# A change to a kernel

A Trainium2 kernel in raw Bass. Each change is traced through the code before it is run; then its result is given, and at the end why.

## The inputs

From the reference program:

~~~python
kernel_name = 'mk_vit_tower_cls_d2_tok_img1024_r4_8c9fb9'
~~~

The reference program's inputs, by name, type and shape:

~~~text
x: float32 [64, 3, 96, 96]
cls_tok: float32 [1, 1, 256]
L0_tok_W: float32 [256, 768]
L0_tok_b: float32 [256]
L0_tok_cls_token: float32 [1, 1, 256]
L0_tok_pos_embedding: float32 [1, 37, 256]
L0_attn_Wq: float32 [256, 256]
L0_attn_Wk: float32 [256, 256]
L0_attn_Wv: float32 [256, 256]
L0_attn_Wo: float32 [256, 256]
L0_ffn_Wr: float32 [256, 8]
L0_ffn_br: float32 [8]
L0_ffn_W1: float32 [8, 256, 1024]
L0_ffn_b1: float32 [8, 1024]
L0_ffn_W2: float32 [8, 1024, 256]
L0_ffn_b2: float32 [8, 256]
L1_attn_Wq: float32 [256, 256]
L1_attn_Wk: float32 [256, 256]
L1_attn_Wv: float32 [256, 256]
L1_attn_Wgamma: float32 [256, 16]
L1_attn_Wf: float32 [256, 16]
L1_attn_Wg1: float32 [256, 16]
L1_attn_Wg2: float32 [16, 256]
L1_attn_Wo: float32 [256, 256]
L1_attn_norm_w: float32 [256]
L1_ffn_W1: float32 [1024, 256]
L1_ffn_b1: float32 [1024]
L1_ffn_W2: float32 [256, 1024]
L1_ffn_b2: float32 [256]
~~~

## The kernel

This version passes the check below. Parts that the changes do not touch are left out, as marked.

~~~python
from contextlib import ExitStack, contextmanager
from itertools import count
import numpy as np
import concourse.bass as bass
from concourse import mybir
F32 = mybir.dt.float32
F32R = mybir.dt.float32r
BF16 = mybir.dt.bfloat16
ALU = mybir.AluOpType
ACT = mybir.ActivationFunctionType
AX = mybir.AxisListType
P = 128
IMAGES = 64
SEQ = 38
PATCHES = SEQ - 2
D = 256
HALVES = D // P
# ... lines 18 to 21 left out
HD = D // HEADS
# ... lines 23 to 27 left out
CHUNKS = 8
CB = IMAGES // CHUNKS
CT = CB * SEQ
CP = CB * PATCHES
IP = CB // 2
# ... lines 33 to 58 left out
def layer_norm_turn(nc, bank, RES, STD, MV, XN, XH, XL, ident, name, loads=(), splits=(),
# ... lines 60 to 63 left out
    with stage(nc, name + "_var", name + "_std", name + "_inv", name + "_normed", name + "_turned",
# ... lines 65 to 74 left out
        if splits or pool_work:
            @block.gpsimd
            def _(pool):
                if pool_first:
                    pool_first(w_lo)
                for n, (raw, hi, lo) in enumerate(splits):
                    pool.wait_ge(w_hi, n + 1)
                    nc.gpsimd.tensor_tensor(lo, raw, hi.bitcast(F32), ALU.subtract).then_inc(w_lo, 1)
# ... lines 83 to 85 left out
        def _(dve):
# ... lines 87 to 90 left out
            def low_part(t):
                dve.wait_ge(hi_ready, t + 1)
                nc.vector.tensor_tensor(
                    xl[:, :, t * P:(t + 1) * P], bank[t % 4][:, 0:D].rearrange("p (m t) -> p m t", m=HALVES),
                    xh[:, :, t * P:(t + 1) * P].bitcast(F32), ALU.subtract).then_inc(lo_ready, 1)
            for t in range(TILES):
# ... lines 97 to 101 left out
                nc.vector.tensor_scalar(XN[:, t % 4, :], RES[:, t, :], MV[:, t, 0:1], STD[:, 2, t:t + 1],
                                        ALU.subtract, ALU.mult).then_inc(normed, 1)
# ... lines 104 to 108 left out
        def _(act):
            act.wait_ge(var_ready, 1)
            nc.scalar.activation(STD[:, 1, :], STD[:, 0, :], ACT.Sqrt).then_inc(std_ready, 1)
            for t in range(TILES):
                act.wait_ge(turned, t + 1)
                nc.scalar.activation(xh[:, :, t * P:(t + 1) * P],
                                     bank[t % 4][:, 0:D].rearrange("p (m t) -> p m t", m=HALVES),
                                     ACT.Copy).then_inc(hi_ready, 1)
# ... lines 117 to 120 left out
                if 0 <= t - first < len(splits):
                    raw, hi, lo = splits[t - first]
                    nc.scalar.activation(hi, raw, ACT.Copy).then_inc(w_hi, 1)
# ... lines 124 to 133 left out
def split_weights(nc, name, pairs):
    with stage(nc, name + "_hi", name + "_lo") as (block, hi_ready, lo_ready):
        @block.scalar
        def _(act):
            for raw, hi, lo in pairs:
                nc.scalar.activation(hi, raw, ACT.Copy).then_inc(hi_ready, 1)
        @block.vector
        def _(dve):
            for n, (raw, hi, lo) in enumerate(pairs):
                dve.wait_ge(hi_ready, n + 1)
                nc.vector.tensor_tensor(lo, raw, hi.bitcast(F32), ALU.subtract).then_inc(lo_ready, 1)
class ResidualTurn:
# ... lines 146 to 148 left out
        self.nc, self.bank, self.ident = nc, bank, ident
# ... lines 150 to 160 left out
    def multiply(self, pe, t):
# ... lines 162 to 164 left out
        ts = slice(t * P, (t + 1) * P)
        passes = [x for k in range(HALVES) for x in split_products(
            self.xh[:, k, ts], self.xl[:, k, ts], self.wh[:, k, :], self.wl[:, k, :])]
# ... lines 168 to 196 left out
    def normalise(self, pool, t):
# ... lines 198 to 200 left out
        self.nc.gpsimd.tensor_scalar(self.XN[:, t % 4, :], self.RES[:, t, :], self.MV[:, t, 0:1],
                                     self.STD[:, 2, t:t + 1], ALU.subtract, ALU.mult).then_inc(self.normed, 1)
    def high(self, act, t):
        act.wait_ge(self.turned, t + 1)
        self.nc.scalar.activation(self.xh[:, :, t * P:(t + 1) * P],
                                  self.turn_bank(t).rearrange("p (m t) -> p m t", m=HALVES),
                                  ACT.Copy).then_inc(self.hi_ready, 1)
    def low(self, dve, t):
        dve.wait_ge(self.hi_ready, t + 1)
        ts = slice(t * P, (t + 1) * P)
        self.nc.vector.tensor_tensor(self.xl[:, :, ts], self.turn_bank(t).rearrange("p (m t) -> p m t", m=HALVES),
                                     self.xh[:, :, ts].bitcast(F32), ALU.subtract).then_inc(self.lo_ready, 1)
TURN_SEMAPHORES = ("product", "sum", "bn", "mv", "std", "inv", "normed", "turned", "x_hi", "x_lo")
def add_product_and_stats(nc, bank, RES, BN, MV, OH, OL, wh, wl, name, pool_work=None):
# ... lines 215 to 246 left out
def build_tower(nc, ins, out):
    with ExitStack() as whole:
# ... lines 249 to 252 left out
        psum = whole.enter_context(nc.psum_tensor("bank", [P, 8, 512], F32))
        bank = [psum[:, i, :] for i in range(8)]
        RES = sb(whole, "residual", [P, TILES, D])
        XH = sb(whole, "x_hi", [P, HALVES, TOKENS], F32R)
        XL = sb(whole, "x_lo", [P, HALVES, TOKENS], F32R)
# ... lines 258 to 264 left out
        xh_c = XH[:, :, :].rearrange("p m (c t) -> p m c t", c=CHUNKS)
        xl_c = XL[:, :, :].rearrange("p m (c t) -> p m c t", c=CHUNKS)
        tokens_stage(nc, sb, bank, ins, RES, BN, MV, ident, identb, hmask)
        with ExitStack() as first:
            woh = sb(first, "att_wo_hi", [P, HALVES, D], F32R)
            wol = sb(first, "att_wo_lo", [P, HALVES, D], F32R)
            softmax_attention(nc, sb, psum, bank, ins, RES, BN, MV, STD, XN, XH, XL, xh_c, xl_c, ident, identb, hmask,
                              woh, wol)
            mixture(nc, sb, bank, ins, RES, BN, MV, STD, XN, XH, XL, ident, woh, wol)
        last_layer(nc, sb, psum, bank, ins, RES, BN, MV, STD, XN, XH, XL, xh_c, xl_c, ident, identb, hmask, out)
def tokens_stage(nc, sb, bank, ins, RES, BN, MV, ident, identb, hmask):
    with ExitStack() as ctx:
# ... lines 277 to 285 left out
        with stage(nc, "loaded", "table_ready", "tokw_hi", "tokw_lo") as (
# ... lines 287 to 296 left out
            def _(act):
                act.wait_ge(loaded, 16 * 8)
                for k in range(KP):
                    nc.scalar.activation(wh[:, k], w[:, k], ACT.Copy).then_inc(w_hi, 1)
            @block.vector
            def _(dve):
# ... lines 303 to 305 left out
                for k in range(KP):
                    dve.wait_ge(w_hi, k + 1)
                    nc.vector.tensor_tensor(wl[:, k], w[:, k], wh[:, k].bitcast(F32),
                                            ALU.subtract).then_inc(w_lo, 1)
# ... lines 310 to 316 left out
        def project(c, parity, split, load):
            xh, xl = XHI[parity], XLO[parity]
            xh_next, xl_next = XHI[1 - parity], XLO[1 - parity]
            with stage(nc, "patch_hi", "patch_lo", "tok_product", "tok_done", "x_loaded") as (
# ... lines 321 to 326 left out
                if split is not None:
                    @block.scalar
                    def _(act):
                        for k in range(KP):
                            nc.scalar.activation(xh_next[:, k, :], x[:, split, k, :], ACT.Copy).then_inc(hi_ready, 1)
                @block.vector
                def _(dve):
                    if split is not None:
                        for k in range(KP):
                            dve.wait_ge(hi_ready, k + 1)
                            nc.vector.tensor_tensor(xl_next[:, k, :], x[:, split, k, :],
                                                    xh_next[:, k, :].bitcast(F32), ALU.subtract).then_inc(lo_ready, 1)
# ... lines 339 to 361 left out
        with stage(nc, "tok_turned", "tok_res", "tok_bn", "tok_mv") as (
# ... lines 363 to 373 left out
            def _(act):
                for t in range(TILES):
                    act.wait_ge(turned, t + 1)
                    nc.scalar.activation(RES[:, t, :], bank[t % 4][:, 0:D], ACT.Copy).then_inc(res_ready, 1)
# ... lines 378 to 386 left out
def softmax_attention(nc, sb, psum, bank, ins, RES, BN, MV, STD, XN, XH, XL, xh_c, xl_c, ident, identb, hmask,
                      woh, wol):
    with ExitStack() as ctx:
# ... lines 390 to 424 left out
        def step(attended, projected, parity):
            attention_step(nc, psum, bank, xh_c, xl_c, ident, identb, emask, b, attended, projected,
# ... lines 427 to 433 left out
def attention_step(nc, psum, bank, xh_c, xl_c, ident, identb, emask, b, c, nxt, now, then):
# ... lines 435 to 441 left out
    def half(s):
        return slice(s * PAD, (s + 1) * PAD)
    out_bank = bank[0][:, 0:4 * SEQ]
    scored = psum[:, 0:PPH, 0:4 * SEQ].rearrange("p g (h k) -> p g h k", k=SEQ)
    with stage(nc, "in_hi", "in_lo", "proj", "roped_c", "roped_s", "roped", "k_wide",
               "v_proj", "v_out", "scores", "maxed", "shifted", "exped", "summed", "inverted",
               "normed", "p_turned", "p_out", "out_t", "out_hi", "out_lo") as (
            block, in_hi, in_lo, proj, roped_c, roped_s, roped, k_wide,
            v_proj, v_out, scores, maxed, shifted, exped, summed, inverted,
            normed, p_turned, p_out, out_t, out_hi, out_lo):
        @block.tensor
        def _(pe):
# ... lines 454 to 469 left out
            def values(p):
# ... lines 471 to 474 left out
                else:
                    pe.wait_ge(v_out, 4 * (p - 1))
# ... lines 477 to 484 left out
            def score(p):
# ... lines 486 to 494 left out
                for m in range(HALVES):
                    for s in range(2):
                        for g in range(PPH):
                            rows = slice(g * QUAD, (g + 1) * QUAD)
                            mm = nc.tensor.matmul(bank[g][half(s), 2 * m * SEQ:2 * (m + 1) * SEQ],
# ... lines 500 to 515 left out
            def attend(p):
                if c is None:
                    return
                pe.wait_ge(shifted, min(p + 2, IP))
# ... lines 520 to 556 left out
        def _(dve):
            def low_in():
                if nxt is None:
                    return
                for m in range(HALVES):
                    nc.vector.tensor_copy(SL[:, m, :, 0:SEQ], xl_c[:, m, nxt, :].bitcast(F32).rearrange(
# ... lines 563 to 581 left out
            def shift(p):
# ... lines 583 to 590 left out
                nc.vector.tensor_tensor(PR[:, p % 2, :, 0:SEQ].rearrange("p (g h) k -> p g h k", g=PPH), scored,
                                        spread(top, 3, SEQ), ALU.subtract).then_inc(shifted, 1)
# ... lines 593 to 600 left out
            def low_out(p):
                if c is None:
                    return
                dve.wait_ge(out_hi, p + 1)
                ts = slice(2 * p * SEQ, 2 * (p + 1) * SEQ)
                nc.vector.tensor_tensor(xl_c[:, :, c, ts], out_bank.rearrange("p (m t) -> p m t", m=HALVES),
                                        xh_c[:, :, c, ts].bitcast(F32), ALU.subtract).then_inc(out_lo, 1)
# ... lines 608 to 615 left out
            low_out(0)
# ... lines 617 to 619 left out
            low_out(1)
# ... lines 621 to 623 left out
            low_out(2)
            low_out(3)
        @block.scalar
        def _(act):
            def high_in():
                if nxt is None:
                    return
                for m in range(HALVES):
                    nc.scalar.activation(SH[:, m, :, 0:SEQ], xh_c[:, m, nxt, :].bitcast(F32).rearrange(
                        "p (b s) -> p b s", b=CB), ACT.Copy).then_inc(in_hi, 1)
# ... lines 634 to 639 left out
            def copy_turned(p):
                if c is None:
                    return
                for q in range(2):
# ... lines 644 to 646 left out
                    nc.scalar.activation(PT[:, 4 * q:4 * q + 4, :],
                                         bank[4 + q][:, :].rearrange("p (g t) -> p g t", g=4),
                                         ACT.Copy).then_inc(p_out, 1)
            def high_out(p):
                if c is None:
                    return
                act.wait_ge(out_t, p + 1)
                nc.scalar.activation(xh_c[:, :, c, 2 * p * SEQ:2 * (p + 1) * SEQ],
                                     out_bank.rearrange("p (m t) -> p m t", m=HALVES),
                                     ACT.Copy).then_inc(out_hi, 1)
            def values_out(p):
# ... lines 658 to 660 left out
                for s in range(2):
                    v4 = bank[6 + p % 2][half(s), 0:D].rearrange("p (g e d) -> p g e d", e=2, d=HD)
                    for e in range(2):
                        nc.scalar.activation(VBn[half(e), 2 * p + s, :, e * HD:(e + 1) * HD],
                                             v4[:, :, e, :], ACT.Copy).then_inc(v_out, 1)
            def keys_in_pair(m):
# ... lines 667 to 669 left out
                for e in range(2):
                    nc.scalar.activation(KXn[:, m, :, e, :], KT[:, m], ACT.Copy,
# ... lines 672 to 676 left out
            high_out(0)
            copy_turned(1)
            exponentials(2)
            high_out(1)
# ... lines 681 to 684 left out
            high_out(2)
# ... lines 686 to 689 left out
            high_out(3)
# ... lines 691 to 715 left out
def mixture(nc, sb, bank, ins, RES, BN, MV, STD, XN, XH, XL, ident, woh, wol):
    with ExitStack() as ctx:
# ... lines 718 to 744 left out
        columns = [slice(s[0] * P, (s[-1] + 1) * P) for s in spans]
# ... lines 746 to 756 left out
        with stage(nc, *("o_" + n for n in TURN_SEMAPHORES),
# ... lines 758 to 781 left out
            def _(pe):
# ... lines 783 to 798 left out
                def output(k):
                    x, c = steps[k]
                    pe.wait_ge(h_lo, FB * (k + 1))
                    if c == 0:
                        pe.wait_ge(w2_lo, 4 * (x + 1))
                    for j, t in enumerate(spans[c]):
                        n = x * TILES + t
                        if n >= 3:
                            pe.wait_ge(gated, n - 2)
                        js = slice(j * P, (j + 1) * P)
                        passes = [y for f in range(FB) for y in split_products(
                            HH[:, k % 2, f, js], HL[:, k % 2, f, js], w2h[:, f, :], w2l[:, f, :])]
                        for i, (left, right) in enumerate(passes):
                            mm = nc.tensor.matmul(bank[4 + n % 3][:, 0:D], left, right,
                                                  start=(i == 0), stop=(i == len(passes) - 1))
                        mm.then_inc(down, 1)
                        q = gate_group(x, t)
                        if q is not None:
                            pe.wait_ge(step, 14)
                            if q >= 1:
                                pe.wait_ge(g_out, q)
                            for i, u in enumerate(spans[q]):
                                mm = nc.tensor.transpose(bank[7][0:EXPERTS, i * P:(i + 1) * P], G[:, u, :],
                                                         ident[:, :])
                            mm.then_inc(g_turned, 1)
                        u = biased_tile(x, t)
                        if u is not None:
                            pe.wait_ge(g_out, SP)
                            if u >= 1:
                                pe.wait_ge(b2_added, u)
                            nc.tensor.matmul(bank[7][:, 0:D], GT[:, u, :], b2[:, :],
                                             start=True, stop=True).then_inc(b2_product, 1)
                for j in range(TILES + LOGITS + 1):
# ... lines 832 to 835 left out
                    for s, ts in enumerate(columns):
                        if j - LOGITS == spans[s][-1]:
# ... lines 838 to 841 left out
                            passes = [y for k in range(HALVES) for y in split_products(
                                wrh[:, k, :], wrl[:, k, :], XH[:, k, ts], XL[:, k, ts])]
# ... lines 844 to 855 left out
                for k in range(len(steps)):
                    if k + 1 < len(steps):
                        hidden(k + 1)
                    output(k)
            @block.scalar
            def _(act):
                def split_w2(q):
                    nc.scalar.activation(w2h[:, 2 * q:2 * q + 2, :], w2[:, 2 * q:2 * q + 2, :],
                                         ACT.Copy).then_inc(w2_hi, 1)
                act.wait_ge(eps_set, 1)
                for j in range(TILES + LOGITS + 1):
                    if j < TILES:
                        line.deviation(act, j)
                    if 0 <= j - LAG < TILES:
                        line.high(act, j - LAG)
                    for s, ts in enumerate(columns):
                        if j - LOGITS == spans[s][-1]:
                            act.wait_ge(logits_t, s + 1)
                            nc.scalar.activation(flat[:, ts], bank[6][0:EXPERTS, 0:len(spans[s]) * P],
                                                 ACT.Copy).then_inc(l_out, 1)
                    if j == 3:
                        act.wait_ge(constants, 16 * 5)
                        nc.scalar.activation(wrh[:], wr[:], ACT.Copy).then_inc(wr_hi, 1)
                    if j in (6, 9):
                        m = (6, 9).index(j)
                        act.wait_ge(w1_next, 16)
                        nc.scalar.activation(w1h[:, m], w1[:, m], ACT.Copy).then_inc(w1_hi, 1)
# ... lines 883 to 887 left out
                for k, (x, c) in enumerate(steps):
# ... lines 889 to 901 left out
                    if k >= 1 and x == 0:
                        for t in spans[c - 1]:
                            q = gate_group(x, t)
                            if q is not None:
                                act.wait_ge(g_turned, q + 1)
                                nc.scalar.activation(flat[:, columns[q]], bank[7][0:EXPERTS, 0:len(spans[q]) * P],
                                                     ACT.Copy).then_inc(g_out, 1)
                    if c == SP - 1 and x + 1 < EXPERTS:
                        act.wait_ge(w1_next, 16 * (x + 2))
                        act.wait_ge(up, FB * (k + 1))
                        nc.scalar.activation(w1h[:, :, :], w1[:, :, :], ACT.Copy).then_inc(w1_hi, 1)
            @block.vector
            def _(dve):
                def split_hidden(k, f):
# ... lines 916 to 920 left out
                    nc.vector.tensor_tensor(HL[:, k % 2, f, 0:n], H[:, i % 4, 0:n],
                                            HH[:, k % 2, f, 0:n].bitcast(F32), ALU.subtract).then_inc(h_lo, 1)
# ... lines 923 to 948 left out
                for j in range(TILES + LAG + 1):
                    if j < TILES:
                        line.add(dve, j)
                    if 0 <= j - LAG - 1 < TILES:
                        line.low(dve, j - LAG - 1)
# ... lines 954 to 959 left out
                    if j == 4:
                        dve.wait_ge(wr_hi, 1)
                        nc.vector.tensor_tensor(wrl[:], wr[:], wrh[:].bitcast(F32), ALU.subtract).then_inc(wr_lo, 1)
# ... lines 963 to 970 left out
                nc.vector.tensor_tensor(PB[:], PB[:], spread(ST[:, 0, :], 2, EXPERTS), ALU.subtract).then_inc(step, 1)
# ... lines 972 to 1005 left out
                for k, (x, c) in enumerate(steps):
                    if x >= 1 and c == 1:
                        for q in range(4):
                            dve.wait_ge(w2_hi, 4 * x + q + 1)
                            qs = slice(2 * q, 2 * q + 2)
                            nc.vector.tensor_tensor(w2l[:, qs, :], w2[:, qs, :], w2h[:, qs, :].bitcast(F32),
                                                    ALU.subtract).then_inc(w2_lo, 1)
# ... lines 1013 to 1017 left out
                    if c == SP - 1 and x + 1 < EXPERTS:
                        dve.wait_ge(w1_hi, x + 3)
                        nc.vector.tensor_tensor(w1l[:, :, :], w1[:, :, :], w1h[:, :, :].bitcast(F32),
                                                ALU.subtract).then_inc(w1_lo, 1)
# ... lines 1022 to 1025 left out
            def _(pool):
                for t in range(TILES):
                    line.normalise(pool, t)
                    if t in (8, 13):
                        m = (8, 13).index(t)
                        pool.wait_ge(w1_hi, m + 1)
                        low = nc.gpsimd.tensor_tensor(w1l[:, m], w1[:, m], w1h[:, m].bitcast(F32), ALU.subtract)
                        if m == 1:
                            low.then_inc(w1_lo, 1)
                for q in range(2):
                    pool.wait_ge(w2_hi, q + 1)
                    qs = slice(2 * q, 2 * q + 2)
                    nc.gpsimd.tensor_tensor(w2l[:, qs, :], w2[:, qs, :], w2h[:, qs, :].bitcast(F32),
                                            ALU.subtract).then_inc(w2_lo, 1)
# ... lines 1040 to 1042 left out
                for q in range(2, 4):
                    pool.wait_ge(w2_hi, q + 1)
                    qs = slice(2 * q, 2 * q + 2)
                    nc.gpsimd.tensor_tensor(w2l[:, qs, :], w2[:, qs, :], w2h[:, qs, :].bitcast(F32),
                                            ALU.subtract).then_inc(w2_lo, 1)
GATE_PARTS = (slice(0, HD), slice(32, 32 + HD), slice(64, 64 + HD))
GATE_ROWS = 64 + HD
def last_layer(nc, sb, psum, bank, ins, RES, BN, MV, STD, XN, XH, XL, xh_c, xl_c, ident, identb, hmask, out):
    Q, K, O = range(3)
    with ExitStack() as ctx:
# ... lines 1053 to 1061 left out
        after = sb(ctx, "after", [P, P], F32R)
# ... lines 1063 to 1068 left out
        with ExitStack() as raw:
# ... lines 1070 to 1081 left out
            blocks = [(slice(HB * r, HB * r + HALF), slice(PAD * (r // 2) + HALF * (r % 2),
                                                           PAD * (r // 2) + HALF * (r % 2) + HALF)) for r in range(4)]
            blocks += [(slice(HB * r + HALF, HB * (r + 1)), slice(PAD * (r // 2) + SEQ, PAD * (r // 2) + SEQ + HB - HALF))
# ... lines 1085 to 1097 left out
        with ExitStack() as inner:
            b = delta_buffers(sb, inner, XN)
            b.update(wh=wh, wl=wl, wvfh=wvfh, wvfl=wvfl, same=same, after=after, past=past, here=here, emask=emask,
                     ident=ident, identb=identb, XH=XH, XL=XL, xh_c=xh_c, xl_c=xl_c,
# ... lines 1102 to 1109 left out
        with ExitStack() as own:
# ... lines 1111 to 1120 left out
            with stage(nc, "o_tile", "g_tile", "gate_ready", "y_ready", "y_bn", "y_mv", "f_loaded", "f_step",
# ... lines 1122 to 1129 left out
                def _(pe):
                    for t in range(TILES):
# ... lines 1132 to 1135 left out
                        ts = slice(t * P, (t + 1) * P)
                        if t >= 2:
                            pe.wait_ge(gate_ready, t - 1)
                        nc.tensor.matmul(bank[4 + t % 2][:, 0:D], G1[:, ts], wg2s[:, :],
# ... lines 1140 to 1142 left out
                        for m in range(HALVES):
                            nc.tensor.matmul(bank[t % 4][:, m * P:(m + 1) * P], XH[:, m, ts], identr[:, :],
                                             start=True, stop=False)
                            mm = nc.tensor.matmul(bank[t % 4][:, m * P:(m + 1) * P], XL[:, m, ts], identr[:, :],
# ... lines 1147 to 1183 left out
            def ternary(i):
                def work(pool, done):
# ... lines 1186 to 1188 left out
                    nc.gpsimd.tensor_tensor(tern[i], up[:], down[:], ALU.subtract).then_inc(done, 1)
# ... lines 1190 to 1197 left out
LANES = IP * HEADS
# ... lines 1199 to 1201 left out
def delta_buffers(sb, ctx, XN):
    spare = XN[:].rearrange("p t d -> p (t d)")
    products = 2 * (HALF - 1) * (HALF - 1)
    return {
        "PA": sb(ctx, "qk_and_ak", [P, 2, IP, HEADS, 2, SEQ]),
        "VH": sb(ctx, "values", [P, 3, IP, HEADS, HD]),
# ... lines 1208 to 1213 left out
        "SV": sb(ctx, "sig_v", [P, IP, KINDS]),
        "GZ": sb(ctx, "step_scale", [P, 3, IP, HEADS]),
        "LF": sb(ctx, "log_f_parts", [P, 2, IP, HEADS], F32R),
        "RX": sb(ctx, "u1_then_rest", [P, LANES, HD]),
        "PD": spare[:, 0:products].rearrange("p (h c s) -> p h c s", h=2, c=HALF - 1),
        "LZ": spare[:, products:products + 4 * LANES].rearrange("p (n i g) -> p n i g", n=4, i=IP),
# ... lines 1220 to 1225 left out
def delta_stage(nc, psum, bank, buffers, c, nxt, z, y):
# ... lines 1227 to 1229 left out
    (wh, wl, wvfh, wvfl, same, after, past, here, emask, ident, identb, XH, XL, xh_c, xl_c) = (buffers[n] for n in (
        "wh", "wl", "wvfh", "wvfl", "same", "after", "past", "here", "emask", "ident", "identb", "XH", "XL",
        "xh_c", "xl_c"))
# ... lines 1233 to 1237 left out
    spans = [slice(t, min(t + 512, TOKENS)) for t in range(0, TOKENS, 512)] if first else []
# ... lines 1239 to 1241 left out
    if y is not None:
        pa_y = PA[:, y % 2].rearrange("p i g x t -> p (i g) x t")
        vh_y = VH[:, y % 3].rearrange("p i g d -> p (i g) d")
        UB = pa_y[:, :, 1, 0:2 * HD]
    def half(s):
        return slice(s * PAD, (s + 1) * PAD)
    def block_rows(r):
        return slice(r * HB, (r + 1) * HB)
# ... lines 1250 to 1255 left out
    def lanes(j):
        return slice(j * LANES // 2, (j + 1) * LANES // 2)
    with stage(nc, "dproj", "sig", "silu", "k_sq", "k_n2", "k_max", "k_log", "k_inv",
# ... lines 1259 to 1261 left out
               "u1_done", "u1_back", "r_done", "r_scaled", "rx_ready", "u2_done", "u2_back", "u_zero", "in_hi",
# ... lines 1263 to 1265 left out
            k_unit, in_pair, v_proj, v_sig, v_out, z_parts, z_act, lf_whole, lf_hi, lf_lo,
            scale_ready, steps_ready, d_log, d_exp,
            dscores, pa_ready, a_in, scale_in, a_taken, t_mult, t_solved, t_out, t_back,
            u1_done, u1_back, r_done, r_scaled, rx_ready, u2_done, u2_back, u_zero, in_hi,
            in_lo, o_done, o_hi, o_lo,
            g1_ready, g1_out, g1_again, g1_lo, wg2_hi, wg2_lo, masks, zeroed):
        @block.tensor
        def _(pe):
            def project(n):
# ... lines 1275 to 1279 left out
                passes = [x for k in range(HALVES) for x in split_products(
                    wh[:, tensor, k, m * P:(m + 1) * P], wl[:, tensor, k, m * P:(m + 1) * P],
                    xh_c[:, k, nxt, :], xl_c[:, k, nxt, :])]
# ... lines 1283 to 1294 left out
                if c is None:
                    return
                passes = [x for k in range(HALVES) for x in split_products(
                    pair(SH, p, k), pair(SL, p, k), wvfh[:, k, :], wvfl[:, k, :])]
                for i, (left, right) in enumerate(passes):
                    mm = nc.tensor.matmul(bank[VALUE_BANKS[p]][:, 0:KINDS], left, right,
                                          start=(i == 0), stop=(i == len(passes) - 1))
                mm.then_inc(v_proj, 1)
            def decay(b):
                if c is None:
                    return
                pe.wait_ge(steps_ready, b + 1)
                if b >= 2:
                    pe.wait_ge(d_exp, b - 1)
                else:
                    pe.wait_ge(v_out, b + 3)
                nc.tensor.matmul(bank[4 + b % 2][:, 0:CT], identb[:, :], spread(past[:, :], 1, HPH),
                                 start=True, stop=False)
                for part in range(2):
                    mm = nc.tensor.matmul(bank[4 + b % 2][:, 0:CT], after[:, :],
                                          MS[:, b % 2, part].rearrange("p g t -> p (g t)"),
                                          start=False, stop=(part == 1))
                mm.then_inc(d_log, 1)
            def score(p):
                if c is None:
                    return
                if p == 0:
# ... lines 1322 to 1328 stand in the diff
                    pe.wait_ge(pa_ready, 4 * p)
                for m in range(HALVES):
                    for e in range(2):
                        ts = slice((2 * m + e) * 2 * SEQ, (2 * m + e + 1) * 2 * SEQ)
                        for s in range(2):
                            for g in range(PPH):
                                rows = slice(g * QUAD, (g + 1) * QUAD)
                                mm = nc.tensor.matmul(psum[half(s), g, ts], KX[rows, m, 2 * p + s, e, :],
                                                      QKc[rows, m, 2 * p + s].rearrange("p x t -> p (x t)"),
                                                      start=True, stop=True)
                mm.then_inc(dscores, 1)
            def low_part(i):
                if not first:
                    return
                passes = [x for k in range(HALVES) for x in split_products(
                    wgh[:, k, :], wgl[:, k, :], XH[:, k, spans[i]], XL[:, k, spans[i]])]
                for n, (left, right) in enumerate(passes):
                    mm = nc.tensor.matmul(bank[i][0:HD, 0:spans[i].stop - spans[i].start], left, right,
                                          start=(n == 0), stop=(n == len(passes) - 1))
                mm.then_inc(g1_ready, 1)
            def a_rows():
                if z is None:
                    return
                for r in range(4):
                    nc.tensor.matmul(psum[half(r // 2), r % 2, 0:HALF],
                                     GZ[block_rows(r), z % 3].rearrange("p i g -> p (i g)"),
                                     ident[block_rows(r), r * HB:r * HB + HALF], start=True, stop=True)
                for t in range(1, HALF):
                    for r in range(4):
                        s, h = r // 2, r % 2
                        mm = nc.tensor.matmul(psum[half(s), h, t * HALF:(t + 1) * HALF],
# ... lines 1360 to 1362 left out
            def inverse_out(k):
# ... lines 1364 to 1370 left out
                for i, t in enumerate(T_BATCHES[k]):
                    for s in range(2):
                        mm = nc.tensor.matmul(psum[half(s), 6 + k % 2, i * LANES:(i + 1) * LANES],
                                              TT[half(s)].rearrange("p h c t -> p (h c) t")[:, :, t],
                                              ident[half(s), half(s)], start=True, stop=True)
                mm.then_inc(t_out, 1)
            def place(lane):
                n = lane % (LANES // 2) * HD
                return slice(n, n + HD)
            def first_half(j):
# ... lines 1381 to 1384 left out
                for lane in range(LANES)[lanes(j)]:
                    for s in range(2):
                        rows = block_rows(2 * s)
                        mm = nc.tensor.matmul(psum[PAD * s:PAD * s + HALF, j, place(lane)],
                                              TS[rows, lane * HALF:(lane + 1) * HALF], vh_y[rows, lane, :],
                                              start=True, stop=True)
                mm.then_inc(u1_done, 1)
            def remainder(j):
                if y is None:
                    return
                pe.wait_ge(u1_back, j + 1)
                for lane in range(LANES)[lanes(j)]:
                    for s in range(2):
                        rows = block_rows(2 * s)
                        mm = nc.tensor.matmul(psum[PAD * s + HB:PAD * s + HB + HALF, j, place(lane)],
                                              pa_y[rows, lane, 1, HALF:SEQ], RX[rows, lane, :],
                                              start=True, stop=True)
                mm.then_inc(r_done, 1)
            def second_half(j):
                if y is None:
                    return
                pe.wait_ge(rx_ready, j + 1)
                for lane in range(LANES)[lanes(j)]:
                    for s in range(2):
                        rows = block_rows(2 * s + 1)
                        mm = nc.tensor.matmul(psum[PAD * s + HB:PAD * s + HB + HALF, j, place(lane)],
# ... lines 1411 to 1428 stand in the diff
            for p in range(IP):
                values(p)
            low_part(0)
            low_part(1)
            project(0)
            project(1)
            low_part(2)
            first_half(0)
            project(2)
            low_part(3)
            project(3)
            low_part(4)
            first_half(1)
            remainder(0)
            key_norm(0)
            remainder(1)
            key_norm(1)
            second_half(0)
# ... lines 1447 to 1454 stand in the diff
            inverse_out(1)
            score(1)
            decay(4)
            decay(5)
            score(2)
            decay(6)
            decay(7)
            inverse_out(2)
            score(3)
        @block.scalar
        def _(act):
            def forget_parts(p):
                if c is None:
                    return
                act.wait_ge(v_proj, p + 1)
                v = bank[VALUE_BANKS[p]][:, D:D + HEADS]
                nc.scalar.activation(LZ[:, 0, p], v, ACT.Relu, scale=-1.0).then_inc(z_parts, 1)
                nc.scalar.activation(LZ[:, 1, p], v, ACT.Abs).then_inc(z_parts, 1)
            def forget_logs():
                if c is None:
                    return
                act.wait_ge(z_parts, 2 * IP)
                nc.scalar.activation(LZ[:, 2], LZ[:, 1], ACT.Exp, scale=-1.0).then_inc(z_act, 1)
                act.wait_ge(z_act, 1)
                nc.scalar.activation(LZ[:, 1], LZ[:, 2], ACT.Ln, bias=1.0).then_inc(z_act, 1)
            def sigmoid_values(p):
# ... lines 1481 to 1507 left out
            def low_high(i):
                if not first:
                    return
                ts = spans[i]
                act.wait_ge(g1_ready, i + 1)
                nc.scalar.activation(G1[GATE_PARTS[0], ts], bank[i][0:HD, 0:ts.stop - ts.start],
                                     ACT.Copy).then_inc(g1_out, 1)
            def inverse_back(k):
# ... lines 1516 to 1519 left out
                nc.scalar.activation(
                    TS[:, 0:LANES * HALF].rearrange("p (l t) -> p t l", t=HALF)[:, T_BATCHES[k][0]:T_BATCHES[k][-1] + 1],
                    bank[6 + k % 2][:, 0:n * LANES].rearrange("p (t l) -> p t l", t=n), ACT.Copy).then_inc(t_back, 1)
            def first_back(j):
                if y is None:
                    return
                act.wait_ge(u1_done, j + 1)
                nc.scalar.activation(RX[:, lanes(j), :], bank[j][:, :].rearrange("p (l d) -> p l d", d=HD),
                                     ACT.Copy).then_inc(u1_back, 1)
            def solution(j):
                if y is None:
                    return
                act.wait_ge(u2_done, j + 1)
                act.wait_ge(u_zero, j + 1)
                for e in range(2):
                    nc.scalar.activation(
                        UB[:, lanes(j), e * HD:(e + 1) * HD].rearrange("p (l e) d -> p e l d", e=2)[:, e],
                        bank[j][:, :].rearrange("p (l e d) -> p e l d", e=2, d=HD)[:, e],
                        ACT.Copy).then_inc(u2_back, 1)
            def padded(m):
                if nxt is None:
                    return
                if c is not None:
                    act.wait_ge(v_proj, IP)
                if first:
                    act.wait_ge(zeroed, 4)
                nc.scalar.activation(by_half(SH[:, m])[:, :, :, 0:HALF],
# ... lines 1547 to 1560 stand in the diff
                sigmoid_values(p)
            sigmoid(0)
            sigmoid(1)
            first_back(0)
            sigmoid(2)
            sigmoid(3)
            for i in range(len(spans)):
                low_high(i)
            first_back(1)
            nc.scalar.preload_act_table_set("natural_log_exp_and_others")
            forget_logs()
            padded(0)
            padded(1)
            inverse_norms()
            solution(0)
# ... lines 1576 to 1584 stand in the diff
            decay(4)
            decay(5)
            decay(6)
            decay(7)
            inverse_back(2)
        @block.vector
        def _(dve):
            def a_out():
                if z is None:
                    return
                dve.wait_ge(a_in, 1)
                nc.vector.tensor_copy(AS[:, :, 0, :], psum[:, 0:2, 0:HALF]).then_inc(scale_in, 1)
                dve.wait_ge(scale_in, 1)
                nc.vector.tensor_tensor(AS[:, :, 1:HALF, :],
                                        psum[:, 0:2, HALF:HALF * HALF].rearrange("p h (t s) -> p h t s", s=HALF),
                                        spread(AS[:, :, 0, 1:HALF], 3, HALF), ALU.mult).then_inc(a_taken, 1)
            def inverse_row(t):
                if z is None:
                    return
                if t == 1:
                    dve.wait_ge(a_taken, 1)
                else:
                    dve.wait_ge(t_solved, t - 1)
                nc.vector.tensor_tensor(PD[:, :, 0:t, 0:t], spread(AS[:, :, t, 0:t], 2, t), TT[:, :, 0:t, 0:t],
                                        ALU.mult).then_inc(t_mult, 1)
                dve.wait_ge(t_mult, t)
                nc.vector.tensor_reduce(TT[:, :, 0:t, t], PD[:, :, 0:t, 0:t], AX.X, ALU.add).then_inc(t_solved, 1)
            def log_forget():
# ... lines 1613 to 1615 left out
                nc.vector.scalar_tensor_tensor(out=LZ[:, 3], in0=LZ[:, 0], scalar=-1.0, in1=LZ[:, 1],
                                               op0=ALU.mult, op1=ALU.subtract).then_inc(lf_whole, 1)
# ... lines 1618 to 1620 left out
                nc.vector.tensor_tensor(LF[:, 1], LZ[:, 3], LF[:, 0].bitcast(F32), ALU.subtract).then_inc(lf_lo, 1)
            def step_scale():
                if c is None:
                    return
                dve.wait_ge(v_sig, IP)
# ... lines 1626 to 1631 left out
                tensor, m = jobs[n]
                dve.wait_ge(sig, n + 1)
                nc.vector.tensor_tensor(QKn[:, m, :, 0 if tensor == Q else 1, :],
                                        images(bank[6 + n % 2][:, 0:CT]), images(SQ[:, n % 2]),
                                        ALU.mult).then_inc(silu, 1)
            def values_of(p):
                if c is None:
                    return
                dve.wait_ge(v_sig, p + 1)
                nc.vector.tensor_tensor(VH[:, c % 3, p].rearrange("p g d -> p (g d)"),
                                        bank[VALUE_BANKS[p]][:, 0:D], SV[:, p, 0:D], ALU.mult).then_inc(v_out, 1)
            def bounded(m):
                if nxt is None:
                    return
                dve.wait_ge(k_n2, m + 1)
                nc.vector.tensor_scalar(NK[:, m, :], bank[6 + m][:, 0:CT], 1e-24, None, ALU.max).then_inc(k_max, 1)
            def unit_key(m):
                if nxt is None:
                    return
                dve.wait_ge(k_inv, m + 1)
                nc.vector.tensor_tensor(QKn[:, m, :, 1, :], QKn[:, m, :, 1, :], images(NK[:, m, :]),
                                        ALU.mult).then_inc(k_unit, 1)
            def weigh(b):
                if c is None:
                    return
                p, m = b // 2, b % 2
# ... lines 1658 to 1664 stand in the diff
                        PA[:, c % 2, p, m * HPH:(m + 1) * HPH].rearrange("p (g e) x t -> p e g x t", e=2)[:, e],
                        psum[:, 0:PPH, n * 2 * SEQ:(n + 1) * 2 * SEQ].rearrange("p g (x t) -> p g x t", x=2),
                        spread(DS[:, b % DECAYS].rearrange("p (g e) t -> p e g t", e=2)[:, e], 2, 2),
                        ALU.mult).then_inc(pa_ready, 1)
            def with_values(j):
                if y is None:
                    return
                dve.wait_ge(r_done, j + 1)
                scale = GZ[:, y % 3].rearrange("p i g -> p (i g)")
                nc.vector.tensor_tensor(RX[:, lanes(j), :], bank[j][:, :].rearrange("p (l d) -> p l d", d=HD),
                                        spread(scale[:, lanes(j)], 2, HD), ALU.mult).then_inc(r_scaled, 1)
# ... lines 1676 to 1691 stand in the diff
                dve.wait_ge(wg2_hi, 1)
                nc.vector.tensor_tensor(wg2s[GATE_PARTS[1], :], wg2[:, :],
                                        wg2s[GATE_PARTS[0], :].bitcast(F32), ALU.subtract).then_inc(wg2_lo, 1)
                for i, ts in enumerate(spans):
                    dve.wait_ge(g1_out, i + 1)
                    nc.vector.tensor_tensor(G1[GATE_PARTS[2], ts], bank[i][0:HD, 0:ts.stop - ts.start],
                                            G1[GATE_PARTS[0], ts].bitcast(F32), ALU.subtract).then_inc(g1_lo, 1)
            def decay_masks():
                if not first:
                    return
                nc.vector.tensor_scalar(past[:, :], here[:, :], 1.0, -MASKED, ALU.subtract,
                                        ALU.mult).then_inc(masks, 1)
                dve.wait_ge(zeroed, 1)
                for s in range(2):
                    nc.vector.tensor_scalar(
                        after[half(s), half(s)].rearrange("p (h s) -> p h s", h=2)[:, :, 0:HALF],
                        here[half(s), :].rearrange("p (h s) -> p h s", h=2), -1.0, 1.0,
                        ALU.mult, ALU.add).then_inc(masks, 1)
            decay_masks()
            a_out()
            for t in range(1, 5):
                inverse_row(t)
            for p in range(IP):
                values_of(p)
            silu_of(0)
            silu_of(1)
            silu_of(2)
            silu_of(3)
            gate_parts()
            step_scale()
            inverse_row(5)
            with_values(0)
            log_forget()
            inverse_row(6)
            bounded(0)
            with_values(1)
# ... lines 1728 to 1735 stand in the diff
            inverse_row(15)
            weigh(2)
            weigh(3)
            unit_key(0)
            unit_key(1)
            inverse_row(16)
            inverse_row(17)
            weigh(4)
            weigh(5)
            inverse_row(18)
            weigh(6)
            weigh(7)
        @block.gpsimd
        def _(pool):
            def keys_in_pair(m, e):
                if c is None:
                    return
                nc.gpsimd.tensor_tensor(
                    by_half(KX[:, m, :, e, :])[:, :, :, 0:HALF], by_half(QKc[:, m, :, 1, :]),
                    spread(spread(spread(emask[:, e], 1, CB), 2, 2), 3, HALF), ALU.mult).then_inc(in_pair, 1)
            def steps(b):
                if c is None:
                    return
                if b == 0:
                    pool.wait_ge(lf_lo, 1)
                if b >= 2:
                    pool.wait_ge(d_log, b - 1)
                heads = slice(b % 2 * HPH, (b % 2 + 1) * HPH)
# ... lines 1764 to 1771 left out
            def clear_pairs(j):
# ... lines 1773 to 1775 left out
                nc.gpsimd.memset(UB[:, lanes(j), :], 0.0).then_inc(u_zero, 1)
# ... lines 1777 to 1796 left out
            if first:
# ... lines 1798 to 1801 left out
                for i, ts in enumerate(spans):
                    pool.wait_ge(g1_out, i + 1)
                    nc.gpsimd.tensor_copy(G1[GATE_PARTS[1], ts], G1[GATE_PARTS[0], ts].bitcast(F32)
# ... lines 1805 to 1808 left out
def ternary_ffn(nc, sb, bank, RES, XH, XL, out, w1t, w2t, b1, b2):
    with ExitStack() as ctx:
# ... lines 1811 to 1814 left out
        with stage(nc, "f_up", "f_act", "f_hi", "f_lo", "f_down", "f_bias", "f_out", "stored") as (
                block, up_ready, acted, h_hi, h_lo, down_ready, biased, out_ready, stored):
            @block.tensor
            def _(pe):
                def hidden(c):
                    n = len(steps[c]) * P
                    ts = slice(steps[c][0] * P, steps[c][0] * P + n)
                    for f in range(FB):
# ... lines 1823 to 1825 left out
                        passes = [(w1t[:, k, f * P:(f + 1) * P], X[:, k, ts]) for k in range(HALVES) for X in (XH, XL)]
# ... lines 1827 to 1830 left out
                def output(c):
                    pe.wait_ge(h_lo, FB * (c + 1))
                    for j, t in enumerate(steps[c]):
                        if t >= 4:
                            pe.wait_ge(out_ready, t - 3)
                        passes = [(X[:, c % 2, f, j * P:(j + 1) * P], w2t[:, f, :]) for f in range(FB) for X in (HH, HL)]
                        for n, (left, right) in enumerate(passes):
                            mm = nc.tensor.matmul(bank[4 + t % 4][:, 0:D], left, right,
                                                  start=(n == 0), stop=(n == len(passes) - 1))
                        mm.then_inc(down_ready, 1)
                hidden(0)
                for c in range(len(steps)):
                    if c + 1 < len(steps):
                        hidden(c + 1)
                    output(c)
# ... lines 1846 to 1857 left out
            def _(dve):
# ... lines 1859 to 1864 left out
                for c, st in enumerate(steps):
# ... lines 1866 to 1868 left out
                    for f in range(FB):
# ... lines 1870 to 1873 left out
                        nc.vector.tensor_tensor(HL[:, c % 2, f, 0:n], H[:, i % 4, 0:n],
                                                HH[:, c % 2, f, 0:n].bitcast(F32), ALU.subtract).then_inc(h_lo, 1)
# ... lines 1876 to 1888 left out
def _constants():
    one = np.float32
    base = one(10000.0)
    half = HD // 2
    inv_freq = one(1.0) / base ** (np.arange(half, dtype=np.float32) / one(half))
# ... lines 1894 to 1965 left out
~~~

## The check

Each version is built for the chip and then run in the instruction-level simulator with its race detector on. The run must end, and the outputs must be finite and agree with the reference within bounds. A version can fail by a data race, a semaphore race, a deadlock, NaN or inf, wrong values, a read of memory that it has not written, or a refusal by the build. The simulator fills memory that was never written with NaN and refuses most reads of bytes that still belong to an earlier tile.

## Change 1, to the kernel above

~~~diff
--- before.py
+++ after.py
@@ -1322,7 +1322,7 @@
                     pe.wait_ge(in_pair, 2 * HALVES)
                     pe.wait_ge(v_out, 2)
                     if y is not None:
-                        pe.wait_ge(o_lo, 2)
+                        pe.wait_ge(o_lo, 4)
                     elif z is not None:
                         pe.wait_ge(a_taken, 1)
                 else:
@@ -1411,18 +1411,20 @@
                                               TS[rows, lane * HALF:(lane + 1) * HALF], RX[rows, lane, :],
                                               start=True, stop=True)
                 mm.then_inc(u2_done, 1)
-            def output():
+            def output(j):
                 if y is None:
                     return
-                pe.wait_ge(u2_back, 4)
-                for p in range(IP):
+                pe.wait_ge(u2_back, 2 * (j + 1))
+                if j == 1 and c is not None:
+                    pe.wait_ge(v_out, 2)
+                for p in (2 * j, 2 * j + 1):
                     for m in range(HALVES):
-                        ts = slice((IP * m + p) * SEQ, (IP * m + p + 1) * SEQ)
+                        ts = slice((2 * m + p % 2) * SEQ, (2 * m + p % 2 + 1) * SEQ)
                         for e in range(2):
                             for s in range(2):
                                 for g in range(PPH):
                                     lane = p * HEADS + m * HPH + 2 * g + e
-                                    mm = nc.tensor.matmul(bank[s][32 * g:32 * g + 32, ts], UB[half(s), lane, :],
+                                    mm = nc.tensor.matmul(bank[2 * j + s][32 * g:32 * g + 32, ts], UB[half(s), lane, :],
                                                           pa_y[half(s), lane, 0, :], start=(e == 0), stop=(e == 1))
                 mm.then_inc(o_done, 1)
             a_rows()
@@ -1447,8 +1449,9 @@
             decay(0)
             second_half(1)
             decay(1)
-            output()
+            output(0)
             decay(2)
+            output(1)
             inverse_out(0)
             score(0)
             decay(3)
@@ -1547,14 +1550,14 @@
                                      by_half(images(xh_c[:, m, nxt, :].bitcast(F32))), ACT.Copy).then_inc(in_hi, 1)
                 nc.scalar.activation(by_half(SL[:, m])[:, :, :, 0:HALF],
                                      by_half(images(xl_c[:, m, nxt, :].bitcast(F32))), ACT.Copy).then_inc(in_lo, 1)
-            def high_out(s):
+            def high_out(j, s):
                 if y is None:
                     return
-                act.wait_ge(o_done, 1)
-                for m in range(HALVES):
-                    nc.scalar.activation(xh_c[:, m, y].rearrange("p (i s t) -> p s i t", s=2, t=SEQ)[:, s],
-                                         bank[s][:, IP * m * SEQ:IP * (m + 1) * SEQ].rearrange(
-                                             "p (i t) -> p i t", t=SEQ), ACT.Copy).then_inc(o_hi, 1)
+                act.wait_ge(o_done, j + 1)
+                nc.scalar.activation(
+                    xh_c[:, :, y].rearrange("p m (i s t) -> p s m i t", s=2, t=SEQ)[:, s, :, 2 * j:2 * j + 2],
+                    bank[2 * j + s][:, 0:4 * SEQ].rearrange("p (m i t) -> p m i t", m=HALVES, t=SEQ),
+                    ACT.Copy).then_inc(o_hi, 1)
             nc.scalar.preload_act_table_set("sigmoid_and_others")
             for p in range(IP):
                 forget_parts(p)
@@ -1576,9 +1579,11 @@
             decay(0)
             solution(1)
             decay(1)
-            high_out(0)
-            high_out(1)
+            high_out(0, 0)
+            high_out(0, 1)
             decay(2)
+            high_out(1, 0)
+            high_out(1, 1)
             inverse_back(0)
             decay(3)
             inverse_back(1)
@@ -1658,7 +1663,7 @@
                 dve.wait_ge(d_exp, b + 1)
                 dve.wait_ge(dscores, p + 1)
                 if y is not None:
-                    dve.wait_ge(o_done, 1)
+                    dve.wait_ge(o_done, 2)
                 for e in range(2):
                     n = 2 * m + e
                     nc.vector.tensor_tensor(
@@ -1676,16 +1681,15 @@
                 dve.wait_ge(r_scaled, j + 1)
                 nc.vector.tensor_tensor(RX[:, lanes(j), :], RX[:, lanes(j), :], vh_y[:, lanes(j), :],
                                         ALU.add).then_inc(rx_ready, 1)
-            def low_out(s):
+            def low_out(j, s):
                 if y is None:
                     return
-                dve.wait_ge(o_hi, 2 * (s + 1))
-                for m in range(HALVES):
-                    ts = xl_c[:, m, y].rearrange("p (i s t) -> p s i t", s=2, t=SEQ)[:, s]
-                    low = nc.vector.tensor_tensor(
-                        ts, bank[s][:, IP * m * SEQ:IP * (m + 1) * SEQ].rearrange("p (i t) -> p i t", t=SEQ),
-                        xh_c[:, m, y].rearrange("p (i s t) -> p s i t", s=2, t=SEQ)[:, s].bitcast(F32), ALU.subtract)
-                low.then_inc(o_lo, 1)
+                dve.wait_ge(o_hi, 2 * j + s + 1)
+                low, high = (t[:, :, y].rearrange("p m (i s t) -> p s m i t", s=2, t=SEQ)[:, s, :, 2 * j:2 * j + 2]
+                             for t in (xl_c, xh_c))
+                nc.vector.tensor_tensor(
+                    low, bank[2 * j + s][:, 0:4 * SEQ].rearrange("p (m i t) -> p m i t", m=HALVES, t=SEQ),
+                    high.bitcast(F32), ALU.subtract).then_inc(o_lo, 1)
             def gate_parts():
                 if not first:
                     return
@@ -1728,8 +1732,9 @@
             bounded(1)
             for t in range(7, 14):
                 inverse_row(t)
-            low_out(0)
-            low_out(1)
+            for j in range(2):
+                for s in range(2):
+                    low_out(j, s)
             inverse_row(14)
             weigh(0)
             weigh(1)
~~~

### Trace

1. The hunks in order.
 - `score(0)` on PE waits `o_lo` 4 instead of 2.
 - `output()` becomes `output(j)`. It waits `u2_back` 2*(j+1), and for j=1 with a current chunk also `v_out` 2. It handles image pairs p = 2j and 2j+1, with columns `(2*m + p%2)*SEQ`, into `bank[2*j + s]`, and raises `o_done` once per call.
 - The PE sequence becomes decay(1), output(0), decay(2), output(1).
 - `high_out(j, s)` on ACT waits `o_done` j+1, reads `bank[2*j+s][:, 0:4*SEQ]`, writes `xh_c` and raises `o_hi` once.
 - The ACT sequence becomes high_out(0,0), high_out(0,1), decay(2), high_out(1,0), high_out(1,1).
 - `weigh` on DVE waits `o_done` 2.
 - `low_out(j, s)` waits `o_hi` 2j+s+1, subtracts into `xl_c` and raises `o_lo` once.
 - The DVE calls become a double loop over j and s.

2. Constants. UB has `2*HD` columns per lane and lands on 32 rows, so HD is 16 and HEADS is 16. The `bank[2 * j + s][32 * g:32 * g + 32` rows with 128 partitions give PPH=4 and HPH=8. CHUNKS=8 and CB=8 give IP=4, and LANES = 64. `lanes(0)` is 0..31 and `lanes(1)` is 32..63.

3. Lanes read by output(j). For j=0, p is 0 and 1, so lane = p*16 + m*8 + 2g + e runs 0..31, which is `lanes(0)`. For j=1 it runs 32..63. `solution(j)` writes `UB[:, lanes(j), ...]` with two increments of `u2_back`, one per e. The wait of 2 therefore covers every UB byte output(0) reads, and 4 covers output(1). As a reader of UB the call is closed.

4. Columns. For j=0, m=0: p=0 gives 0:38 and p=1 gives 38:76. For m=1 they are 76:114 and 114:152. For j=1, p=2 and 3 give the same columns in banks 2 and 3. The reader takes 0:152 as (m i t), i = p%2. The destination view `p s m i t` sliced at `2*j:2*j+2` picks image pairs 2j, 2j+1, with s the image within the pair. Values and shapes agree, four dimensions with the partition on each side. The slice is 152 fp32, inside one 2 KiB bank.

5. Semaphore totals. `o_done` reaches 2. `o_hi` reaches 4 in the ACT order (0,0),(0,1),(1,0),(1,1), and thresholds 1,2,3,4 on DVE follow the same order. `o_lo` reaches 4, matching score(0). `weigh` waits `o_done` 2. Each of these has one incrementing engine, so no wait can be met by a different stream.

6. Do banks 2 and 3 still hold values when output(1) writes? `values(p)` writes `bank[VALUE_BANKS[p]]`. Its table is left out, but decay(0) and decay(1), on banks 4 and 5, wait `v_out` 3 and 4, while score(0), on banks 0..3, waits `v_out` 2. This agrees with pairs 0 and 1 in banks 2 and 3. The new `pe.wait_ge(v_out, 2)` covers the DVE readers, and these wait on `v_sig` from ACT first. With `c is None` no values were written.

7. Do banks 0 and 1 still hold something live when output(0) writes? `second_half(j)` writes `psum[PAD * s + HB:..., j, place(lane)]`, which is bank j, for 32 lanes of 16 columns: all 512 columns. `solution(j)` reads `bank[j][:, :]`. So bank 0 is released by `u2_back` 2, and bank 1 only by `u2_back` 4. Output(0) writes `bank[2*0 + s]`, so bank 0 for s=0 and bank 1 for s=1. Its only wait is `u2_back` 2.

8. Could another wait put solution(1) before output(0)? On PE the order is second_half(0), decay(0), second_half(1), decay(1), output(0). Decay(1) has b=1: `steps_ready` 2 and `v_out` 4. `steps(1)` on Pool shows neither the `d_log` wait (b >= 2) nor the `lf_lo` wait (b == 0); a few of its lines are left out, and no printed line ties it to solution(1). `values_of` on DVE comes from `v_sig`, early on ACT. The wait on `d_exp` starts at decay(2), after output(0). With `c is None`, the decays return at once and even those waits vanish.

9. On ACT the order is solution(0), decay(0), solution(1), decay(1). Solution(1) starts only after `u2_done` 2, which second_half(1) raises, and `u_zero` 2. At the moment `u2_back` is 2, ACT has finished solution(0) alone. PE can then go straight to output(0), whose s=1 matmuls with start on e=0 write columns 0:152 of bank 1 on rows 32g..32g+31, all four quadrants. Solution(1) reads those same bytes, twice, for e=0 and e=1. No edge orders the two. The old form waited `u2_back` 4 before touching either bank, so this ordering went with the hunk.

10. Consequence. The Trainium skill's PSUM page says a TensorE write and a ScalarE access to one bank and quadrant at once raise a collision, and that PSUM must be guarded by bank and quadrant. Here the bytes even coincide. If PE gets there first, lanes 32 and up in UB take output sums instead of solutions; if ACT is first, values hold. Either way the accesses are unordered, and the detector sees it in every stage with y set.

11. Remaining places: deadlock. ACT decay(2) needs `d_log` 3, from PE decay(2), which needs `d_exp` 1 from ACT decay(0) and comes before output(1). Output(1) needs `u2_back` 4 from solution(1), ahead of ACT's high_out calls. DVE low_out follows and score(0) waits on it after inverse_out(0). No cycle in the printed lines.

12. Weighing. Indices, counts and operand shapes hold. The fault is the write of bank 1 by output(0) before solution(1) has read it, present on every schedule as a missing order. A wrong value would be its result only on some timings, so the forecast is a data race reported first.

Verdict before the run: it fails with a data race (chance of passing: 4 in 100).

### Result

The version failed with a data race.

~~~text
PsumBankConflict: PSUM bank conflict (core 0): Activation READ(bank) and the earlier PE WRITE(bank) both use PSUM bank 1, partitions 0-31, and nothing orders them: the earlier instruction is PE instruction #9288 and engine Activation is only synchronized with PE instructions through #9280.
Prior Instruction I-15212 :  PE Matmult out=[dt.float32@bank_set+512:[[4096, 32], [1, 38]]] in=[dt.float32@qk_and_ak_89_set+622592:[[9728, 64], [1, 38]], dt.float32@qk_and_ak_89_set+622630:[[9728, 64], [1, 32]]] start_tensor_calc=True stop_tensor_calc=False tile_size=(64, 32) tile_position=(64, 0) 
Current Instruction I-15606 : ACT Activation wait:S[u_zero]>=2 out=[dt.float32@qk_and_ak_89_set+2470:[[9728, 128], [152, 16], [1, 16]]] in=[dt.float32@bank_set+512:[[4096, 128], [32, 16], [1, 16]], 0, 1, 0] func=ActivationFunctionType.Copy  update:S[u2_back]++1
~~~

## Trying a fix

Step 9 found it: PE #9288 is `output(0)`, s=1, g=0, writing bank 1 (`bank_set+512`, `tile_position=(64, 0)`); ACT I-15606, waiting `u_zero` 2, is the e=0 read of `solution(1)`. ACT is synchronized only through #9280. Give each half a bank its own `solution(j)` frees.

~~~diff
--- before.py
+++ after.py
@@ -1416,5 +1416,5 @@
                     return
                 pe.wait_ge(u2_back, 2 * (j + 1))
-                if j == 1 and c is not None:
+                if c is not None:
                     pe.wait_ge(v_out, 2)
                 for p in (2 * j, 2 * j + 1):
@@ -1425,5 +1425,5 @@
                                 for g in range(PPH):
                                     lane = p * HEADS + m * HPH + 2 * g + e
-                                    mm = nc.tensor.matmul(bank[2 * j + s][32 * g:32 * g + 32, ts], UB[half(s), lane, :],
+                                    mm = nc.tensor.matmul(bank[2 * s + j][32 * g:32 * g + 32, ts], UB[half(s), lane, :],
                                                           pa_y[half(s), lane, 0, :], start=(e == 0), stop=(e == 1))
                 mm.then_inc(o_done, 1)
@@ -1557,5 +1557,5 @@
                 nc.scalar.activation(
                     xh_c[:, :, y].rearrange("p m (i s t) -> p s m i t", s=2, t=SEQ)[:, s, :, 2 * j:2 * j + 2],
-                    bank[2 * j + s][:, 0:4 * SEQ].rearrange("p (m i t) -> p m i t", m=HALVES, t=SEQ),
+                    bank[2 * s + j][:, 0:4 * SEQ].rearrange("p (m i t) -> p m i t", m=HALVES, t=SEQ),
                     ACT.Copy).then_inc(o_hi, 1)
             nc.scalar.preload_act_table_set("sigmoid_and_others")
@@ -1689,5 +1689,5 @@
                              for t in (xl_c, xh_c))
                 nc.vector.tensor_tensor(
-                    low, bank[2 * j + s][:, 0:4 * SEQ].rearrange("p (m i t) -> p m i t", m=HALVES, t=SEQ),
+                    low, bank[2 * s + j][:, 0:4 * SEQ].rearrange("p (m i t) -> p m i t", m=HALVES, t=SEQ),
                     high.bitcast(F32), ALU.subtract).then_inc(o_lo, 1)
             def gate_parts():
~~~

`output(0)` now takes banks 0 and 2, `output(1)` banks 1 and 3, so `u2_back` 2 and 4 free banks 0 and 1 exactly. Bank 2 is written earlier, behind `v_out` 2, which `decay(1)` has already exceeded with 4, so no new deadlock arises. Counts and columns stay. Both readers follow the same index. The risk is a left-out user of bank 2 or 3, or a hidden second fault; both seem small. Chance of passing: 88 in 100.

The patched version passed the check.

The run confirms that with `bank[2 * s + j]` at all three places the simulator finds no unordered access and the values agree; the patched version was not run on a chip. The patch cures the fault and keeps the split, so `output(0)` need not wait for `solution(1)`. With `c` set, the `v_out` 2 wait, which now stands in both calls of `output`, orders nothing new, since `decay(1)` waits 4; without `c` it is skipped. No printed line shows another place to mend.

## Why change 1 failed

The deciding rule is in the Trainium skill's PSUM page: two engines must be ordered per bank and quadrant, so a wait at or ahead of a write has to cover the last reader of the bank and quadrants written. Before the change, `pe.wait_ge(u2_back, 4)` stood ahead of every output write and covered both calls of `solution`. A chip can be harmed: an overlap raises a collision, and a write that lands first destroys unread solutions.

The trace in hindsight. The forecast was right; steps 7 to 9 decided it. Step 9 is false in "reads those same bytes, twice, for e=0 and e=1": the view `(l e d) -> p e l d` splits the lanes, so e=0 reads columns 32k to 32k+15 and e=1 the other 16 of each 32, each column once. Step 6 rested on the left-out `VALUE_BANKS`, step 8 partly on left-out lines of `steps`, and step 11 on the left-out ACT `decay` body. The pass of the patched version does not print that table, and does not need it: with `c` set, `decay(1)` waits `v_out` 4, which covers all four pairs before `output(0)`.

To carry over. When a PSUM-writing step is split into parts with lower wait thresholds, list for each part every bank it writes, not only the data it reads, and check that its threshold, or a wait ahead of it on the same engine, covers the last access by another engine to the same bank and quadrants.
